# A change to a kernel

A Trainium2 kernel in raw Bass. Each change is traced through the code before it is run; then its result is given, and at the end why.

## The inputs

The reference program's inputs, by name, type and shape:

~~~text
x: float32 [32, 32, 512]
ctx_1024: float32 [32, 257, 512]
mask_Bx1xSxS2_bf1: bool [32, 1, 32, 257]
L0_xattn_Wq: float32 [512, 512]
L0_xattn_bq: float32 [512]
L0_xattn_Wk: float32 [512, 512]
L0_xattn_bk: float32 [512]
L0_xattn_Wv: float32 [512, 512]
L0_xattn_bv: float32 [512]
L0_xattn_Wo: float32 [512, 512]
L0_xattn_bo: float32 [512]
L0_xattn_rel_emb: float32 [2047, 16]
L0_attn_q_weight: float32 [512, 16, 32]
L0_attn_v_weight: float32 [512, 16, 32]
L0_attn_out_w: float32 [512, 512]
L0_attn_out_b: float32 [512]
L0_ffn_w_gate: int32 [1536, 512]
L0_ffn_w_up: int32 [1536, 512]
L0_ffn_w_down: int32 [512, 1536]
~~~

## The kernel

This version passes the check below. Parts that the changes do not touch are left out, as marked.

~~~python
import math
from contextlib import ExitStack
import concourse.bass as bass
from concourse import mybir
ALU = mybir.AluOpType
ACT = mybir.ActivationFunctionType
AX = mybir.AxisListType
F32 = mybir.dt.float32
F32R = mybir.dt.float32r
I32 = mybir.dt.int32
U8 = mybir.dt.uint8
P = 128
BANK = 512
Q32 = 32
HI, LO = 0, 1
# ... lines 16 to 19 left out
):
    NB, T, D = x.shape
    S = ctx_in.shape[1]
    HD = q_weight.shape[2]
    H = q_weight.shape[1]
    HID = w_gate.shape[0]
    DC = D // P
    G = H * HD // P
    HG = P // HD
    TOK = NB * T
    NT = TOK // P
# ... lines 31 to 33 left out
    NPAIR = NB // 2
    NJ = HID // P
# ... lines 36 to 38 left out
    INV = 1.0 / math.sqrt(HD)
    WSCALE = 1.0 / 127.0
    EPS = 1e-5
    assert (T, HD, D, S, NB) == (Q32, Q32, BANK, SF + 1, Q32) and RL <= 288
    RLP = 288
    rel_dram = nc.dram_tensor("rel_scratch", (H, RLP), F32, kind="Internal").ap()
    vtail_dram = nc.dram_tensor("vtail_scratch", (NB, D), F32, kind="Internal").ap()
    with ExitStack() as keep:
        def sb(name, shape, dt=F32, stack=keep):
            return stack.enter_context(nc.sbuf_tensor(name, shape, dt))
        def sem(name):
            return keep.enter_context(nc.semaphore(name))
        bank = [keep.enter_context(nc.psum_tensor(f"bank{i}", [P, BANK], F32)) for i in range(8)]
        ident = sb("ident", [P, P])
        blockmask = sb("blockmask", [P, P])
# ... lines 54 to 60 stand in the diff
        std = sb("std", [P, NT])
        r0 = sb("r0", [P, NT])
        r1 = sb("r1", [P, NT])
        r2 = sb("r2", [P, NT])
        rstd = sb("rstd", [P, NT])
        bqs = sb("bqs", [P, G])
# ... lines 67 to 81 stand in the diff
        qbd = sb("qbd", [P, 2, 2, G, P], F32R, ph1)
        qT = sb("qT", [P, G, TOK], F32, ph1)
        qtmp = sb("qtmp", [P, BANK], F32, ph1)
# ... lines 85 to 94 left out
        maskf_rel = maskf[:].rearrange("p b s -> p (b s)")[0:H, 0:RLP]
        xnT = oT[:].rearrange("p g t b -> p g (t b)")
        tail_nat = ctxn[:, 1, 0]
# ... lines 98 to 120 stand in the diff
        p2 = sb("p2", [P, H, Q32], F32, ph2)
        p2T = sb("p2T", [P, H, Q32], F32, ph2)
        m2 = sb("m2", [P, H], F32, ph2)
        s2 = sb("s2", [P, H], F32, ph2)
# ... lines 125 to 143 stand in the diff
        ctx_in_s = [sem(f"ctx_in{i}") for i in range(2)]
        vtail_in = sem("vtail_in")
        mask_in = sem("mask_in")
# ... lines 147 to 150 left out
        split_filled, hi_made, lo_made = sem("split_filled"), sem("hi_made"), sem("lo_made")
# ... lines 152 to 156 left out
        v_filled, v_made = sem("v_filled"), sem("v_made")
# ... lines 158 to 161 left out
        o_filled, o_moved = sem("o_filled"), sem("o_moved")
        qbd_made, bm_made, ktail_made = sem("qbd_made"), sem("bm_made"), sem("ktail_made")
        ln_step, ln_var, ln_std, xh_made, xh_used = (
            sem(n) for n in ("ln_step", "ln_var", "ln_std", "xh_made", "xh_used"))
# ... lines 166 to 171 stand in the diff
        xb_made = sem("xb_made")
        x2t_filled, x2t_made = sem("x2t_filled"), sem("x2t_made")
        q2_filled, q2_made = sem("q2_filled"), sem("q2_made")
        qn_filled, qn_made = sem("qn_filled"), sem("qn_made")
        dq_made, l_filled, l_read, e2_made, p2T_made, pbd_made = (
            sem(n) for n in ("dq_made", "l_filled", "l_read", "e2_made", "p2T_made", "pbd_made"))
        l2_made = sem("l2_made")
        q2bd_made = sem("q2bd_made")
        z_filled, z_moved = sem("z_filled"), sem("z_moved")
        dve2 = sem("dve2")
        y_filled, x2_made = sem("y_filled"), sem("x2_made")
        x3_filled, x3_hi, x3_lo = sem("x3_filled"), sem("x3_hi"), sem("x3_lo")
# ... lines 184 to 191 left out
        N0 = DC + DC + 2
# ... lines 193 to 198 left out
        def _(sp):
            def w_nat(w):
                return w.rearrange("(c p) n -> p c n", p=P)
            sp.dma_start(wk_nat, w_nat(wk)).then_inc(wk_in, 16)
            sp.dma_start(wv_nat, w_nat(wv)).then_inc(wv_in, 16)
            sp.dma_start(xres[:], x_bt).then_inc(x_in, 16)
# ... lines 205 to 210 stand in the diff
                                 ctx_in[2 * q + b, 0:SF, :].rearrange("(c p) m -> p c m", p=P)
                                 ).then_inc(ctx_in_s[par], 16)
# ... lines 213 to 223 left out
            sp.wait_ge(rel_out, 16)
            for t in range(T):
                src = bass.AP(rel_dram.tensor, T - 1 - t, [[RLP, HG], [HG * RLP, G], [1, S]])
                sp.dma_start(relbias[t:P:T, :, :], src).then_inc(relb_in, 16)
            sp.wait_ge(xt_filled, 8)
            for i in range(NT):
                for t in range(4):
                    sp.dma_start(xres[t * NB:(t + 1) * NB, i, :], x[:, 4 * i + t, :]).then_inc(xr_in, 16)
            sp.wait_ge(split_filled, 2 * DC + 1)
            sp.wait_ge(vt_out, 16)
            load_ctx(1, 1)
            sp.wait_ge(pads_made, 1)
            load_vtail(0)
            def step(p, par, ctx_more):
                if ctx_more:
                    wait_alone(sp, split_filled, N0 + 8 * p + 4)
                    load_ctx(p + 2, par)
                wait_alone(sp, bm_made, 2 * p + 2)
                load_mask(p + 1)
                wait_alone(sp, o_filled, 2 * p + 2)
                load_vtail(p + 1)
            step(0, 0, True)
            with sp.Fori(0, (NPAIR - 4) // 2) as it:
                for u in range(2):
# ... lines 248 to 267 stand in the diff
                        sp.wait_ge(wf_made, half * NJ + j - 1)
                    load_w(j, j)
                with sp.Fori(0, (NJ - 2) // 2) as it:
                    for u in range(2):
                        wait_alone(sp, wf_made, 2 * it + (half * NJ + u + 1))
                        load_w(2 * it + (u + 2), u)
            for half in range(2):
                for i in range(4):
                    k = 4 * half + i
                    sp.wait_ge(x3_made, k + 1)
# ... lines 278 to 280 left out
            sp.wait_ge(out_stored, 16 * 4 * NT)
        @block.gpsimd
        def _(pool):
            step_n = [0]
            def link(ins):
                step_n[0] += 1
                ins.then_inc(pool_step, 1)
                pool.wait_ge(pool_step, step_n[0])
# ... lines 289 to 299 left out
            for k in range(HG):
                link(pool.affine_select(out=eye32[:], in_=eye32[:], compare_op=ALU.not_equal, fill=1.0,
                                        base=-Q32 * k, pattern=[[-1, Q32]], channel_multiplier=1))
# ... lines 303 to 320 left out
            def prepare(q, first):
                if not first:
                    pool.wait_ge(s_filled, 8 * q)
                for b in range(2):
                    t3 = qtmp[:].rearrange("p (g h t) -> p g h t", g=G, h=HG)
                    for g in range(G):
                        src = qT[:, g, bass.ds((2 * q + b) * T, T)].unsqueeze(1).to_broadcast([P, HG, T])
# ... lines 328 to 340 left out
                wait_alone(pool, mask_in, 16 * 2 * HG * (q + 1))
                pool.tensor_scalar(maskf[:], masku[:], -1.0, 3.0e38, ALU.add, ALU.mult).then_inc(ktail_made, 1)
                wait_alone(pool, ktail_made, 2 * q + 1)
                pool.tensor_scalar(maskf[:], maskf[:], 4.0, None, ALU.mult).then_inc(ktail_made, 1)
# ... lines 345 to 352 left out
            pool.wait_ge(lo_made, N0)
            pool.wait_ge(relb_in, 16 * T)
# ... lines 355 to 377 stand in the diff
                    wait_alone(pool, fw_filled, 3 * n - 3)
                pool.tensor_copy(w_f[:, par], w_int[:, par]).then_inc(wf_made, 1)
# ... lines 380 to 386 left out
        def _(pe):
# ... lines 388 to 468 left out
            def scores(p, b, g, first):
                n = 4 * b + g
                if n == 0:
                    pe.wait_ge(lo_made, N0 + 8 * p + 8)
                    pe.wait_ge(qbd_made, p + 1)
                if not (first and n < 2):
                    pe.wait_ge(s_biased, 8 * p + n - 1)
                ins = mm3(bank[4 + n % 2][:, 0:SP_], lambda a: qbd[:, a, b, g, :],
                          lambda c: kT[:, c, g, b, :], True, True)
                ins.then_inc(s_filled, 1)
            def probs_turn(p, b, c, first):
                if c == 0:
                    pe.wait_ge(norm_done, 2 * p + b + 1)
                if not (first and b == 0 and c == 0):
                    pe.wait_ge(pt_made, 6 * p + 3 * b + c)
                for g in range(G):
                    ins = pe.transpose(bank[6][:, g * P:(g + 1) * P], Pn[:, b, g, c * P:(c + 1) * P], ident[:])
                ins.then_inc(pt_filled, 1)
            def attend(p, par, b, first):
                pe.wait_ge(pt_made, 6 * p + 3 * b + 3)
                if b == 0:
                    pe.wait_ge(v_made, 4 * p + 4)
                    vt_wait(p, par)
                if not (first and b == 0):
                    pe.wait_ge(o_moved, 2 * p + b)
                for g in range(G):
                    cols = slice(g * P, (g + 1) * P)
                    for c in range(3):
                        lhs = V[:, par, 2 * b + c, cols] if c < 2 else vtail[:, b, cols]
                        ins = pe.matmul(bank[7][:, cols], lhs, PT[:, b, c, cols], start=c == 0, stop=c == 2)
                ins.then_inc(o_filled, 1)
# ... lines 500 to 511 left out
            def step(p, par, first=False, more=True):
# ... lines 513 to 531 left out
                attend(p, par, 1, first)
            project(0, 0)
            step(0, 0, first=True)
# ... lines 535 to 588 stand in the diff
                    if n >= 2:
                        pe.wait_ge(q2_made, n - 1)
                    for k in range(DC):
# ... lines 592 to 622 stand in the diff
                for h in range(H):
                    g, r = divmod(h, HG)
                    ins = pe.matmul(bank[2][r * Q32:(r + 1) * Q32, g * P:(g + 1) * P],
# ... lines 626 to 648 stand in the diff
                k = 3 * n + w
                if not (isinstance(n, int) and k < 2):
# ... lines 651 to 670 left out
            def ffn_step(n, par, half, prev, first_down=False, more=True):
                if more:
                    weights(n + 1, 1 - par, 0)
                gate_up(n, par, half, 0, g_filled, g_made)
                if more:
                    weights(n + 1, 1 - par, 1)
                gate_up(n, par, half, 1, u_filled, h_made)
                if more:
# ... lines 679 to 691 stand in the diff
                        ffn_step(2 * it + (base + 2 + u), u, half, True)
                ffn_step(base + NJ - 2, 0, half, True)
                ffn_step(base + NJ - 1, 1, half, True, more=half == 0)
                down(base + NJ - 1, 1, False, True)
        @block.scalar
        def _(act):
            fill = 0
            for dst in (wkT, wvT):
                for k in range(DC):
                    act.wait_ge(split_filled, fill + 1)
                    act.copy(dst[:, HI, k, :], bank[fill % 2][:]).then_inc(hi_made, 1)
                    fill += 1
            act.wait_ge(split_filled, fill + 1)
            act.copy(ctailT[:, HI], bank[fill % 2][:].rearrange("p (k r) -> p k r", k=DC)).then_inc(hi_made, 1)
            fill += 1
            for k in range(DC):
                act.wait_ge(wq_filled, k + 1)
                act.copy(wqT[:, k, :], bank[2 + k % 2][:]).then_inc(wq_made, 1)
# ... lines 710 to 739 left out
            def exps(p, b):
                act.wait_ge(max_made, 2 * p + b + 1)
                for g in range(G):
                    act.activation(Pn[:, b, g, 0:S], Pn[:, b, g, 0:S], ACT.Exp, bias=nmax[:, b, g:g + 1],
                                   accum_out=ssum[:, b, g:g + 1]).then_inc(exp_done, 1)
            def out_move(p, b):
                act.wait_ge(o_filled, 2 * p + b + 1)
                for h in range(HG):
                    rows = slice(h * Q32, (h + 1) * Q32)
                    src = bank[7][rows, :].rearrange("p (g h t) -> p g h t", g=G, h=HG)[:, :, h, :]
                    ins = act.copy(oT[rows, :, :, bass.ds(2 * p + b, 1)], src.unsqueeze(3))
                ins.then_inc(o_moved, 1)
# ... lines 752 to 757 left out
            def step(p, par, more=True):
                if more:
                    for m in range(DC):
                        turn_hi(p + 1, m)
                    keys_hi(p + 1, 0)
                exps(p, 0)
                if more:
                    keys_hi(p + 1, 1)
                exps(p, 1)
                if more:
                    keys_hi(p + 1, 2)
                    keys_hi(p + 1, 3)
                    for i in range(4):
                        values_out(p + 1, 1 - par, i)
                out_move(p, 0)
                out_move(p, 1)
            act.wait_ge(pads_made, 2)
            step(0, 0)
# ... lines 776 to 836 stand in the diff
                if not (isinstance(n, int) and n < 1):
                    act.wait_ge(h_made, n)
                act.activation(sg[:], bank[2][:], ACT.Silu, scale=WSCALE).then_inc(g_made, 1)
                if more:
                    w_hi(n + 1, 1 - par, 1)
                act.wait_ge(h_made, n + 1)
# ... lines 843 to 851 stand in the diff
            ffn_step(2 * NJ - 1, 1, more=False)
        @block.vector
        def _(dve):
            ln_n = [0]
            xh_n = [0]
            def link(ins):
# ... lines 858 to 863 stand in the diff
                    ins = dve.bn_stats(stats[:, i, :], xres[:, i, :])
                link(ins)
                for i in tiles:
                    ins = dve.bn_aggr(mv[:, i, :], stats[:, i, :])
                link(ins)
# ... lines 869 to 879 stand in the diff
            fill = 0
            for dst in (wkT, wvT):
# ... lines 882 to 887 left out
            dve.tensor_tensor(ctailT[:, LO], bank[fill % 2][:].rearrange("p (k r) -> p k r", k=DC),
                              ctailT[:, HI].bitcast(F32), ALU.subtract).then_inc(lo_made, 1)
# ... lines 890 to 936 left out
            def step(p, first=False, more=True):
# ... lines 938 to 954 left out
                    probs_out(p, n)
            step(0, first=True)
# ... lines 957 to 982 stand in the diff
                ins.then_inc(dve2, 1)
# ... lines 984 to 1006 stand in the diff
                link2(dve.tensor_tensor(p2[:], e2[:], hs(rs2[:]), ALU.mult))
                if i:
# ... lines 1009 to 1030 stand in the diff
                                  ALU.subtract).then_inc(fw_lo, 1)
            def ffn_step(n, par, more=True):
                if more:
                    w_lo(n + 1, 1 - par, 0)
                    w_lo(n + 1, 1 - par, 1)
                dve.wait_ge(u_filled, n + 1)
                dve.wait_ge(g_made, n + 1)
                if not (isinstance(n, int) and n < 1):
                    dve.wait_ge(h_lo, n)
                dve.scalar_tensor_tensor(hf[:], bank[3][:], WSCALE, sg[:], ALU.mult, ALU.mult).then_inc(h_made, 1)
                dve.wait_ge(h_hi, n + 1)
                dve.tensor_tensor(hT[:, par, LO, :], hf[:], hT[:, par, HI, :].bitcast(F32), ALU.subtract
                                  ).then_inc(h_lo, 1)
                if more:
# ... lines 1045 to 1053 stand in the diff
                ffn_step(base + NJ - 1, 1, more=half == 0)
                dve.wait_ge(d_done, base + NJ)
                for t in range(4):
                    i = 4 * half + t
                    dve.scalar_tensor_tensor(xres[:, i, :], bank[4 + t][:], WSCALE, xres[:, i, :],
                                             ALU.mult, ALU.add).then_inc(x3_made, 1)
# ... lines 1060 to 1080 left out
~~~

## The check

Each version is built for the chip and then run in the instruction-level simulator with its race detector on. The run must end, and the outputs must be finite and agree with the reference within bounds. A version can fail by a data race, a semaphore race, a deadlock, NaN or inf, wrong values, a read of memory that it has not written, or a refusal by the build. The simulator fills memory that was never written with NaN and refuses most reads of bytes that still belong to an earlier tile. The race detector takes semaphore waits and drains, with what follows from them, as order. Queue order serves between TensorE's matmuls and transposes, except in the row-tile case below; on another engine it does not order a compute instruction's write after an earlier compute instruction's read, whatever the distance. It also counts as data races, when nothing orders them, two engines on one PSUM bank and 32-partition quadrant, reads included; two matmuls from different row tiles of one tiling mode into one bank and quadrant; and two Pool instructions in which different Q7 cores both read or both write the same 16 partitions, the cores being counted from each operand's start partition. A wait on an engine's compute instruction covers its earlier compute instructions. Most reads of SBUF or PSUM bytes last written under another tensor's name are refused, padding included.

## Change 1, to the kernel above

~~~diff
--- before.py
+++ after.py
@@ -54,7 +54,6 @@
         eye32 = sb("eye32", [P, Q32])
         halfneg = sb("halfneg", [P, P])
         xres = sb("xres", [P, NT, D])
-        oT = sb("oT", [P, G, T, NB])
         stats = sb("stats", [P, NT, 6])
         mv = sb("mv", [P, NT, 2])
         ve = sb("ve", [P, NT])
@@ -67,15 +66,18 @@
         bqc = sb("bqc", [P, G])
         bkc = sb("bkc", [P, G])
         bvc = sb("bvc", [P, G])
+        bo_bc = sb("bo_bc", [P, D])
+        ob_bc = sb("ob_bc", [P, D])
         ph1 = ExitStack()
         wkT = sb("wkT", [P, 2, DC, D], F32R, ph1)
         wvT = sb("wvT", [P, 2, DC, D], F32R, ph1)
+        ctxn = sb("ctxn", [P, 2, DC, D], F32, ph1)
+        V = sb("V", [P, 2, 4, D], F32, ph1)
+        oT = sb("oT", [P, G, T, NB], F32, ph1)
         relbias = sb("relbias", [P, G, S], F32, ph1)
         biasmask = sb("biasmask", [P, 2, G, S], F32, ph1)
-        ctxn = sb("ctxn", [P, 2, DC, D], F32, ph1)
         ctxT = sb("ctxT", [P, 2, DC, BANK], F32R, ph1)
         kT = sb("kT", [P, 2, G, 2, SP_], F32R, ph1)
-        V = sb("V", [P, 2, 4, D], F32, ph1)
         vtail = sb("vtail", [P, 2, D], F32, ph1)
         Pn = sb("Pn", [P, 2, G, SC], F32, ph1)
         PT = sb("PT", [P, 2, 3, BANK], F32, ph1)
@@ -98,23 +100,23 @@
         ctailT = ctxT[:, :, :, 0:P]
         ph1.close()
         ph2 = ExitStack()
-        wo_nat = sb("wo_nat", [P, DC, D], F32, ph2)
-        woT = sb("woT", [P, DC, D], F32, ph2)
-        qw = sb("qw", [P, DC, D], F32, ph2)
         vw = sb("vw", [P, DC, D], F32, ph2)
         ow_nat = sb("ow_nat", [P, DC, D], F32, ph2)
         owT = sb("owT", [P, DC, D], F32, ph2)
-        mbd = sb("mbd", [P, G, P], F32, ph2)
         w2 = sb("w2", [P, G, D], F32, ph2)
-        xn2T = sb("xn2T", [P, DC, TOK], F32, ph2)
-        xh = sb("xh", [P, 4, D], F32, ph2)
+        wo_nat = sb("wo_nat", [P, DC, D], F32, ph2)
+        qw = sb("qw", [P, DC, D], F32, ph2)
+        woT = sb("woT", [P, DC, D], F32, ph2)
+        xh_first = sb("xh_first", [P, 4, D], F32, ph2)
+        sb("over_oT", [P, G, TOK], F32, ph2)
         q2T = sb("q2T", [P, G, TOK], F32, ph2)
         q2n = sb("q2n", [P, NT, D], F32, ph2)
-        q2bd = sb("q2bd", [P, G, 4, HG, Q32], F32, ph2)
+        mbd = sb("mbd", [P, G, P], F32, ph2)
+        q2bd = sb("q2bd", [P, 2, G, 4, HG, Q32], F32, ph2)
         sq = sb("sq", [P, D], F32, ph2)
         qsq = sb("qsq", [P, H], F32, ph2)
-        hqsq = sb("hqsq", [P, H], F32, ph2)
-        dq = sb("dq", [P, H, Q32], F32, ph2)
+        hqsq = sb("hqsq", [P, 2, H], F32, ph2)
+        dq = sb("dq", [P, 2, H, Q32], F32, ph2)
         lg = sb("lg", [P, H, Q32], F32, ph2)
         lg2 = sb("lg2", [P, H, Q32], F32, ph2)
         e2 = sb("e2", [P, H, Q32], F32, ph2)
@@ -125,19 +127,22 @@
         rs2 = sb("rs2", [P, H], F32, ph2)
         pbd = sb("pbd", [P, H, 4, Q32], F32, ph2)
         zT = sb("zT", [P, G, P], F32, ph2)
-        bo_bc = sb("bo_bc", [P, D], F32, ph2)
-        ob_bc = sb("ob_bc", [P, D], F32, ph2)
+        w_int = sb("w_int", [P, 2, 3, D], I32, ph2)
+        w_f = sb("w_f", [P, 2, 3, D], F32, ph2)
         ph2.close()
+        oT2 = oT[:].rearrange("p g t b -> p g (t b)")
+        xn2T = oT2
+        xh = (xh_first, wo_nat)
         ph3 = ExitStack()
-        xh3 = sb("xh3", [P, 4, D], F32, ph3)
+        wT = sb("wT", [P, 2, 3, 2, D], F32R, ph3)
+        sb("over_w2", [P, G, D], F32, ph3)
         xn3T = sb("xn3T", [P, 2, DC, TOK], F32R, ph3)
-        w_int = sb("w_int", [P, 2, 3, D], I32, ph3)
-        w_f = sb("w_f", [P, 2, 3, D], F32, ph3)
-        wT = sb("wT", [P, 2, 3, 2, D], F32R, ph3)
+        xh3 = sb("xh3", [P, NT, D], F32, ph3)
         sg = sb("sg", [P, BANK], F32, ph3)
         hf = sb("hf", [P, BANK], F32, ph3)
         hT = sb("hT", [P, 2, 2, BANK], F32R, ph3)
         ph3.close()
+        bc_in = sem("bc_in")
         wk_in, wv_in, wq_in, x_in, tail_in, xr_in, bias_in = (
             sem(n) for n in ("wk_in", "wv_in", "wq_in", "x_in", "tail_in", "xr_in", "bias_in"))
         rel_in, rel_out, relb_in, vt_out = (sem(n) for n in ("rel_in", "rel_out", "relb_in", "vt_out"))
@@ -166,6 +171,7 @@
         ob_made = sem("ob_made")
         w_b_in = sem("w_b_in")
         w_in2 = sem("w_in2")
+        ow_in = sem("ow_in")
         wt_filled, wt_made = sem("wt_filled"), sem("wt_made")
         m_filled, m_made = sem("m_filled"), sem("m_made")
         r1_filled, x1_made = sem("r1_filled"), sem("x1_made")
@@ -205,6 +211,8 @@
             sp.wait_ge(zero_made, 1)
             sp.dma_start(tail_nat[0:NB, :], ctx_in[:, SF, :]).then_inc(tail_in, 16)
             sp.dma_start(wq_nat, w_nat(wq)).then_inc(wq_in, 16)
+            for dst, src in ((bo_bc, bo), (ob_bc, out_b)):
+                sp.dma_start(dst[:], src.rearrange("(o n) -> o n", o=1).to_broadcast([P, D])).then_inc(bc_in, 16)
             def load_ctx(q, par):
                 for b in range(2):
                     sp.dma_start(ctxn[:, par, 2 * b:2 * b + 2, :],
@@ -248,20 +256,20 @@
                     step(2 * it + 1 + u, (1 + u) % 2, True)
             step(NPAIR - 3, 1, True)
             step(NPAIR - 2, 0, False)
-            sp.wait_ge(o_moved, 2 * NPAIR)
+            last = NPAIR - 1
+            sp.wait_ge(split_filled, N0 + 8 * last + 8)
             sp.dma_start(wo_nat[:], w_nat(wo)).then_inc(w_b_in, 16)
+            sp.wait_ge(v_filled, 4 * last + 4)
+            sp.dma_start(ow_nat[:], w_nat(out_w)).then_inc(ow_in, 16)
             sp.dma_start(qw[:], q_weight.rearrange("(c p) h d -> p c (h d)", p=P)).then_inc(w_in2, 16)
             sp.dma_start(vw[:], v_weight.rearrange("(c p) h d -> p c (h d)", p=P)).then_inc(w_in2, 16)
-            sp.dma_start(ow_nat[:], w_nat(out_w)).then_inc(w_in2, 16)
-            sp.dma_start(bo_bc[:], bo.rearrange("(o n) -> o n", o=1).to_broadcast([P, D])).then_inc(w_in2, 16)
-            sp.dma_start(ob_bc[:], out_b.rearrange("(o n) -> o n", o=1).to_broadcast([P, D])).then_inc(w_in2, 16)
+            sp.wait_ge(o_filled, 2 * NPAIR)
             def load_w(j, par):
                 sp.dma_start(w_int[:, par, 0, :], w_gate[bass.ds(j * P, P), :]).then_inc(wi_in[par], 16)
                 sp.dma_start(w_int[:, par, 1, :], w_up[bass.ds(j * P, P), :]).then_inc(wi_in[par], 16)
                 sp.dma_start(w_int[:, par, 2, :].rearrange("p (c k) -> p c k", c=DC),
                              w_down[:, bass.ds(j * P, P)].rearrange("(c p) k -> p c k", p=P)
                              ).then_inc(wi_in[par], 16)
-            sp.wait_ge(x2_made, NT)
             for half in range(2):
                 for j in range(2):
                     if half:
@@ -355,23 +363,31 @@
             prepare(0, True)
             with pool.Fori(1, NPAIR) as q:
                 prepare(q, False)
+            for i in range(NT):
+                if i == 0:
+                    pool.wait_ge(xr_in, 16 * 4 * NT)
+                    pool.wait_ge(bc_in, 32)
+                pool.tensor_tensor(xres[:, i, :], xres[:, i, :], bo_bc[:], ALU.add).then_inc(xb_made, 1)
             pool.wait_ge(o_moved, 2 * NPAIR)
             pool.memset(q2bd[:], 0.0).then_inc(zero_made, 1)
             pool.memset(pbd[:], 0.0).then_inc(zero_made, 1)
             pool.wait_ge(zero_made, 3)
-            pool.wait_ge(xr_in, 16 * 4 * NT)
-            pool.wait_ge(w_in2, 16 * 5)
-            for i in range(NT):
-                pool.tensor_tensor(xres[:, i, :], xres[:, i, :], bo_bc[:], ALU.add).then_inc(xb_made, 1)
             for i in range(NT):
                 pool.wait_ge(q2_made, 4 * (i // 4) + 4)
-                if i:
-                    pool.wait_ge(l_filled, i)
+                if i >= 2:
+                    pool.wait_ge(l_filled, i - 1)
                 src = q2T[:, :, i * P:(i + 1) * P].rearrange("p g (n s) -> p g n s", n=4)
                 for h in range(HG):
-                    ins = pool.tensor_copy(q2bd[h * Q32:(h + 1) * Q32, :, :, h, :],
+                    ins = pool.tensor_copy(q2bd[h * Q32:(h + 1) * Q32, i % 2, :, :, h, :],
                                            src[h * Q32:(h + 1) * Q32])
                 ins.then_inc(q2bd_made, 1)
+                if i == 3:
+                    pool.wait_ge(xh_made, 2 * NT)
+                    pool.wait_ge(q2bd_made, 4)
+                    for j in range(NT):
+                        pool.tensor_tensor(xres[:, j, :], xres[:, j, :], ob_bc[:], ALU.add).then_inc(xb_made, 1)
+                    pool.wait_ge(xb_made, 2 * NT)
+            pool.wait_ge(q2bd_made, NT)
             def convert(n, j2, half, par):
                 pool.wait_ge(wi_in[par], 48 * j2 + 48 * (half * NJ // 2 + 1))
                 if not (isinstance(n, int) and n < 2):
@@ -535,54 +551,64 @@
             with pe.Fori(0, (NPAIR - 2) // 2) as it:
                 for u in range(2):
                     step(2 * it + 1 + u, (1 + u) % 2)
-            step(NPAIR - 1, 1, more=False)
-            pe.wait_ge(o_moved, 2 * NPAIR)
-            wt = 0
-            pe.wait_ge(w_b_in, 16)
-            for k in range(DC):
-                if k >= 2:
-                    pe.wait_ge(wt_made, k - 1)
+            last = NPAIR - 1
+            def turn_weight(n):
+                nat, k = (wo_nat, ow_nat)[n // DC], n % DC
+                if k == 0:
+                    pe.wait_ge((w_b_in, ow_in)[n // DC], 16)
+                if n >= 2:
+                    pe.wait_ge(wt_made, n - 1)
                 for c in range(DC):
-                    ins = pe.transpose(bank[k % 2][:, c * P:(c + 1) * P], wo_nat[:, c, k * P:(k + 1) * P], ident[:])
+                    ins = pe.transpose(bank[n % 2][:, c * P:(c + 1) * P], nat[:, c, k * P:(k + 1) * P], ident[:])
                 ins.then_inc(wt_filled, 1)
-            pe.wait_ge(wt_made, DC)
+            for g in range(G):
+                scores(last, 0, g, False)
+            turn_weight(0)
+            turn_weight(1)
+            for g in range(G):
+                scores(last, 1, g, False)
+            turn_weight(2)
+            turn_weight(3)
+            for c in range(3):
+                probs_turn(last, 0, c, False)
+                turn_weight(4 + c)
+            probs_turn(last, 1, 0, False)
+            turn_weight(7)
+            probs_turn(last, 1, 1, False)
+            attend(last, 1, 0, False)
+            probs_turn(last, 1, 2, False)
+            pe.wait_ge(w_in2, 32)
+            for g in range(G):
+                cols = slice(g * P, (g + 1) * P)
+                for k in range(DC):
+                    ins = pe.matmul(bank[2][:, cols], vw[:, k, cols], qw[:, k, cols], start=k == 0, stop=k == DC - 1)
+            ins.then_inc(m_filled, 1)
+            attend(last, 1, 1, False)
+            pe.wait_ge(m_made, 1)
+            for g in range(G):
+                pe.wait_ge(wt_made, 2 * DC + max(g - 1, 0))
+                ins = pe.matmul(bank[g % 2][:], mbd[:, g, :], owT[:, g, :], start=True, stop=True)
+                ins.then_inc(wt_filled, 1)
             pe.wait_ge(ob_made, 4)
-            oTf = oT[:].rearrange("p g t b -> p g (t b)")
             for i in range(NT):
                 if i >= 2:
                     pe.wait_ge(x1_made, i - 1)
                 for k in range(DC):
-                    ins = pe.matmul(bank[2 + i % 2][:], oTf[:, k, i * P:(i + 1) * P], woT[:, k, :],
+                    ins = pe.matmul(bank[2 + i % 2][:], oT2[:, k, i * P:(i + 1) * P], woT[:, k, :],
                                     start=k == 0, stop=k == DC - 1)
                 ins.then_inc(r1_filled, 1)
-            pe.wait_ge(w_in2, 16 * 5)
-            for k in range(DC):
-                pe.wait_ge(wt_made, DC + k - 1)
-                for c in range(DC):
-                    ins = pe.transpose(bank[k % 2][:, c * P:(c + 1) * P], ow_nat[:, c, k * P:(k + 1) * P], ident[:])
-                ins.then_inc(wt_filled, 1)
-            for g in range(G):
-                for k in range(DC):
-                    cols = slice(g * P, (g + 1) * P)
-                    ins = pe.matmul(bank[4][:, cols], vw[:, k, cols], qw[:, k, cols], start=k == 0, stop=k == DC - 1)
-            ins.then_inc(m_filled, 1)
-            pe.wait_ge(m_made, 1)
-            pe.wait_ge(wt_made, 2 * DC)
-            for g in range(G):
-                pe.wait_ge(wt_made, 2 * DC + g - 1)
-                ins = pe.matmul(bank[g % 2][:], mbd[:, g, :], owT[:, g, :], start=True, stop=True)
-                ins.then_inc(wt_filled, 1)
-            pe.wait_ge(x1_made, NT)
-            for half in range(2):
+            pe.wait_ge(wt_made, 3 * DC)
+            def turn_x2(half):
+                pe.wait_ge(xh_made, 8 + 4 * half + 4)
                 for k in range(DC):
                     n = DC * half + k
-                    pe.wait_ge(xh_made, 8 + 4 * half + 4)
                     if n >= 2:
                         pe.wait_ge(x2t_made, n - 1)
                     for c in range(4):
-                        ins = pe.transpose(bank[2 + n % 2][:, c * P:(c + 1) * P],
-                                           xh[:, c, k * P:(k + 1) * P], ident[:])
+                        ins = pe.transpose(bank[n % 2][:, c * P:(c + 1) * P],
+                                           xh[half][:, c, k * P:(k + 1) * P], ident[:])
                     ins.then_inc(x2t_filled, 1)
+            def queries2(half):
                 pe.wait_ge(x2t_made, 4 * half + 4)
                 for g in range(G):
                     n = G * half + g
@@ -592,31 +618,32 @@
                         ins = pe.matmul(bank[5 + n % 2][:], qw[:, k, g * P:(g + 1) * P],
                                         xn2T[:, k, half * BANK:(half + 1) * BANK], start=k == 0, stop=k == DC - 1)
                     ins.then_inc(q2_filled, 1)
-                for c in range(4):
-                    i = 4 * half + c
-                    pe.wait_ge(q2_made, 4 * half + 4)
-                    if i >= 1:
-                        pe.wait_ge(qn_made, i)
-                    for g in range(G):
-                        ins = pe.transpose(bank[7][:, g * P:(g + 1) * P], q2T[:, g, i * P:(i + 1) * P], ident[:])
-                    ins.then_inc(qn_filled, 1)
-            pe.wait_ge(wt_made, 3 * DC)
-            pe.wait_ge(m_made, 1)
-            for i in range(NT):
+            def turn_q2(i):
+                pe.wait_ge(q2_made, 4 * (i // 4) + 4)
+                if i >= 2:
+                    pe.wait_ge(qn_made, i - 1)
+                for g in range(G):
+                    ins = pe.transpose(bank[(4, 7)[i % 2]][:, g * P:(g + 1) * P],
+                                       q2T[:, g, i * P:(i + 1) * P], ident[:])
+                ins.then_inc(qn_filled, 1)
+            def logits2(i):
                 pe.wait_ge(dq_made, i + 1)
                 pe.wait_ge(q2bd_made, i + 1)
+                if i == 0:
+                    pe.wait_ge(x2t_made, 8)
                 if i >= 2:
                     pe.wait_ge(l_read, i - 1)
                 L = bank[i % 2]
-                pe.matmul(L[:], halfneg[:], dq[:].rearrange("p h s -> p (h s)"), start=True, stop=False,
+                pe.matmul(L[:], halfneg[:], dq[:, i % 2].rearrange("p h s -> p (h s)"), start=True, stop=False,
                           skip_group_check=True)
                 for n in range(4):
                     for g in range(G):
                         ins = pe.matmul(L[n * Q32:(n + 1) * Q32, g * P:(g + 1) * P],
                                         q2T[:, g, i * P + n * Q32:i * P + (n + 1) * Q32],
-                                        q2bd[:, g, n].rearrange("p h s -> p (h s)"),
+                                        q2bd[:, i % 2, g, n].rearrange("p h s -> p (h s)"),
                                         start=False, stop=g == G - 1, skip_group_check=True)
                 ins.then_inc(l_filled, 1)
+            def attend2(i):
                 pe.wait_ge(pbd_made, i + 1)
                 if i >= 1:
                     pe.wait_ge(z_moved, i)
@@ -626,23 +653,44 @@
                                     q2n[:, i, h * HD:(h + 1) * HD], pbd[:, h].rearrange("p n t -> p (n t)"),
                                     start=True, stop=True, skip_group_check=True)
                 ins.then_inc(z_filled, 1)
+            def project2(i):
                 pe.wait_ge(z_moved, i + 1)
+                if i == 0:
+                    pe.wait_ge(qn_made, NT)
                 if i >= 2:
                     pe.wait_ge(x2_made, i - 1)
                 for g in range(G):
                     ins = pe.matmul(bank[3 + i % 2][:], zT[:, g, :], w2[:, g, :], start=g == 0, stop=g == G - 1)
                 ins.then_inc(y_filled, 1)
-            pe.wait_ge(x2_made, NT)
-            for half in range(2):
-                for k in range(DC):
-                    n = DC * half + k
-                    pe.wait_ge(xh_made, 16 + 4 * half + 4)
-                    if n >= 2:
-                        pe.wait_ge(x3_lo, n - 1)
+            turn_x2(0)
+            queries2(0)
+            turn_x2(1)
+            for i in range(4):
+                turn_q2(i)
+            queries2(1)
+            logits2(0)
+            logits2(1)
+            for i in range(4, 8):
+                turn_q2(i)
+            for i in range(NT):
+                attend2(i)
+                if i + 2 < NT:
+                    logits2(i + 2)
+                project2(i)
+            def turn_x3(half):
+                pe.wait_ge(xh_made, 16 + 4 * half + 4)
+                if half == 0:
+                    pe.wait_ge(q2_made, 8)
+                else:
+                    pe.wait_ge(x2_made, NT)
+                    pe.wait_ge(x3_lo, 4)
+                for k in range(DC):
+                    if half == 0 and k >= 2:
+                        pe.wait_ge(x3_lo, k - 1)
+                    b = bank[4 + k] if half else bank[5 + k % 2]
                     for c in range(4):
-                        ins = pe.transpose(bank[n % 2][:, c * P:(c + 1) * P], xh3[:, c, k * P:(k + 1) * P], ident[:])
+                        ins = pe.transpose(b[:, c * P:(c + 1) * P], xh3[:, 4 * half + c, k * P:(k + 1) * P], ident[:])
                     ins.then_inc(x3_filled, 1)
-            pe.wait_ge(x3_lo, 8)
             def weights(n, par, w, first=False):
                 if w == 0:
                     pe.wait_ge(wf_made, n + 1)
@@ -679,13 +727,21 @@
                     weights(n + 1, 1 - par, 2)
                 if prev:
                     down(n - 1, 1 - par, first_down, False)
+            turn_x3(0)
+            pe.wait_ge(l_read, NT)
+            pe.wait_ge(z_moved, NT)
+            pe.wait_ge(x2_made, NT)
             for w in range(3):
                 weights(0, 0, w)
+            pe.wait_ge(x3_lo, 4)
             for half in range(2):
                 base = half * NJ
+                ffn_step(base, 0, half, False)
                 if half:
                     pe.wait_ge(x3_made, 4)
-                ffn_step(base, 0, half, False)
+                else:
+                    turn_x3(1)
+                    pe.wait_ge(x3_lo, 8)
                 ffn_step(base + 1, 1, half, True, first_down=True)
                 with pe.Fori(0, (NJ - 4) // 2) as it:
                     for u in range(2):
@@ -776,61 +832,82 @@
             with act.Fori(0, (NPAIR - 2) // 2) as it:
                 for u in range(2):
                     step(2 * it + 1 + u, (1 + u) % 2)
-            step(NPAIR - 1, 1, more=False)
-            for k in range(DC):
-                act.wait_ge(wt_filled, k + 1)
-                act.copy(woT[:, k, :], bank[k % 2][:]).then_inc(wt_made, 1)
-            for k in range(DC):
-                act.wait_ge(wt_filled, DC + k + 1)
-                act.copy(owT[:, k, :], bank[k % 2][:]).then_inc(wt_made, 1)
-            for g in range(G):
-                act.wait_ge(wt_filled, 2 * DC + g + 1)
-                act.copy(w2[:, g, :], bank[g % 2][:]).then_inc(wt_made, 1)
-            for half in range(2):
-                act.wait_ge(ln_var, 2 + half)
+            last = NPAIR - 1
+            def weight_out(n):
+                dst, k = (woT, owT, w2)[n // DC], n % DC
+                act.wait_ge(wt_filled, n + 1)
+                act.copy(dst[:, k, :], bank[n % 2][:]).then_inc(wt_made, 1)
+            weight_out(0)
+            weight_out(1)
+            exps(last, 0)
+            weight_out(2)
+            weight_out(3)
+            exps(last, 1)
+            for n in range(4, 8):
+                weight_out(n)
+            out_move(last, 0)
+            out_move(last, 1)
+            for n in range(8, 12):
+                weight_out(n)
+            def sqrt_(half, n):
+                act.wait_ge(ln_var, n)
                 act.activation(std[:, 4 * half:4 * half + 4], ve[:, 4 * half:4 * half + 4], ACT.Sqrt
                                ).then_inc(ln_std, 1)
+            def x2t_out(half):
                 for k in range(DC):
                     n = DC * half + k
                     act.wait_ge(x2t_filled, n + 1)
-                    act.copy(xn2T[:, k, half * BANK:(half + 1) * BANK], bank[2 + n % 2][:]).then_inc(x2t_made, 1)
+                    act.copy(xn2T[:, k, half * BANK:(half + 1) * BANK], bank[n % 2][:]).then_inc(x2t_made, 1)
+            def q2_out(half):
                 for g in range(G):
                     n = G * half + g
                     act.wait_ge(q2_filled, n + 1)
                     act.copy(q2T[:, g, half * BANK:(half + 1) * BANK], bank[5 + n % 2][:]).then_inc(q2_made, 1)
-                for c in range(4):
-                    i = 4 * half + c
-                    act.wait_ge(qn_filled, i + 1)
-                    act.copy(q2n[:, i, :], bank[7][:]).then_inc(qn_made, 1)
+            def qn_out(i):
+                act.wait_ge(qn_filled, i + 1)
+                act.copy(q2n[:, i, :], bank[(4, 7)[i % 2]][:]).then_inc(qn_made, 1)
+            def z_out(i):
+                act.wait_ge(z_filled, i + 1)
+                if i >= 1:
+                    act.wait_ge(y_filled, i)
+                act.copy(zT[:].rearrange("p g c -> p (g c)"), bank[2][:]).then_inc(z_moved, 1)
+            def x3_out(half):
+                for k in range(DC):
+                    n = DC * half + k
+                    act.wait_ge(x3_filled, n + 1)
+                    b = bank[4 + k] if half else bank[5 + k % 2]
+                    act.copy(xn3T[:, HI, k, half * BANK:(half + 1) * BANK], b[:]).then_inc(x3_hi, 1)
+            sqrt_(0, 2)
+            sqrt_(1, 3)
+            x2t_out(0)
+            q2_out(0)
+            x2t_out(1)
+            for i in range(4):
+                qn_out(i)
+            q2_out(1)
+            for i in range(4, 8):
+                qn_out(i)
             act.wait_ge(zero_made, 3)
             for i in range(NT):
                 act.wait_ge(l2_made, i + 1)
                 act.activation(e2[:], lg2[:], ACT.Exp, scale=2.0 * INV).then_inc(e2_made, 1)
+                if i >= 1:
+                    z_out(i - 1)
                 act.wait_ge(p2T_made, i + 1)
-                if i >= 1:
-                    act.wait_ge(z_filled, i)
                 for n in range(4):
                     rows = slice(n * Q32, (n + 1) * Q32)
                     ins = act.copy(pbd[rows, :, n, :], p2T[rows, :, :])
                 ins.then_inc(pbd_made, 1)
-                act.wait_ge(z_filled, i + 1)
-                if i >= 1:
-                    act.wait_ge(y_filled, i)
-                act.copy(zT[:].rearrange("p g c -> p (g c)"), bank[2][:]).then_inc(z_moved, 1)
-            for n in range(8):
-                half, k = divmod(n, DC)
-                if k == 0:
-                    act.wait_ge(ln_var, 4 + half)
-                    act.activation(std[:, 4 * half:4 * half + 4], ve[:, 4 * half:4 * half + 4], ACT.Sqrt
-                                   ).then_inc(ln_std, 1)
-                act.wait_ge(x3_filled, n + 1)
-                act.copy(xn3T[:, HI, k, half * BANK:(half + 1) * BANK], bank[n % 2][:]).then_inc(x3_hi, 1)
+                if i == 5:
+                    sqrt_(0, 4)
+            z_out(NT - 1)
+            x3_out(0)
             def w_hi(n, par, w):
                 act.wait_ge(fw_filled, 3 * n + w + 1)
                 if w == 2 and not (isinstance(n, int) and n < 2):
                     act.wait_ge(d_done, n - 1)
                 act.copy(wT[:, par, w, HI, :], bank[(3 * par + w) % 2][:]).then_inc(fw_hi, 1)
-            def ffn_step(n, par, more=True):
+            def ffn_step(n, par, more=True, turned=False):
                 if more:
                     w_hi(n + 1, 1 - par, 0)
                 act.wait_ge(g_filled, n + 1)
@@ -843,9 +920,14 @@
                 act.copy(hT[:, par, HI, :], hf[:]).then_inc(h_hi, 1)
                 if more:
                     w_hi(n + 1, 1 - par, 2)
+                if turned:
+                    x3_out(1)
             for w in range(3):
                 w_hi(0, 0, w)
-            with act.Fori(0, (2 * NJ - 2) // 2) as it:
+            sqrt_(1, 5)
+            ffn_step(0, 0, turned=True)
+            ffn_step(1, 1)
+            with act.Fori(1, NJ - 1) as it:
                 for u in range(2):
                     ffn_step(2 * it + u, u)
             ffn_step(2 * NJ - 2, 0)
@@ -858,6 +940,12 @@
                 ln_n[0] += 1
                 ins.then_inc(ln_step, 1)
                 dve.wait_ge(ln_step, ln_n[0])
+            def newton(r):
+                link(dve.reciprocal(r0[:, r], std[:, r]))
+                link(dve.tensor_tensor(r1[:, r], r0[:, r], r0[:, r], ALU.mult))
+                link(dve.tensor_tensor(r2[:, r], r1[:, r], ve[:, r], ALU.mult))
+                link(dve.tensor_scalar(r1[:, r], r2[:, r], -0.5, 1.5, ALU.mult, ALU.add))
+                link(dve.tensor_tensor(rstd[:, r], r1[:, r], r0[:, r], ALU.mult))
             def layernorm(tiles, dst, slot, stds):
                 lo, n = tiles[0], len(tiles)
                 for i in tiles:
@@ -869,11 +957,7 @@
                 r = slice(lo, lo + n)
                 dve.tensor_scalar(ve[:, r], mv[:, r, 1], EPS, None, ALU.add).then_inc(ln_var, 1)
                 dve.wait_ge(ln_std, stds)
-                link(dve.reciprocal(r0[:, r], std[:, r]))
-                link(dve.tensor_tensor(r1[:, r], r0[:, r], r0[:, r], ALU.mult))
-                link(dve.tensor_tensor(r2[:, r], r1[:, r], ve[:, r], ALU.mult))
-                link(dve.tensor_scalar(r1[:, r], r2[:, r], -0.5, 1.5, ALU.mult, ALU.add))
-                link(dve.tensor_tensor(rstd[:, r], r1[:, r], r0[:, r], ALU.mult))
+                newton(r)
                 for i in tiles:
                     dve.tensor_scalar(dst[:, i - slot, :], xres[:, i, :], mv[:, i, 0:1], rstd[:, i:i + 1],
                                       ALU.subtract, ALU.mult).then_inc(xh_made, 1)
@@ -957,26 +1041,34 @@
             with dve.Fori(1, NPAIR - 1) as p:
                 step(p)
             step(NPAIR - 1, more=False)
+            dve.wait_ge(m_filled, 1)
+            dve.scalar_tensor_tensor(mbd[:], bank[2][:].rearrange("p (g c) -> p g c", g=G), INV,
+                                     blockmask[:].unsqueeze(1).to_broadcast([P, G, P]), ALU.mult, ALU.mult
+                                     ).then_inc(m_made, 1)
             dve.wait_ge(o_moved, 2 * NPAIR)
-            oTf = oT[:].rearrange("p g t b -> p g (t b)")
             for g in range(G):
-                dve.tensor_scalar(oTf[:, g, :], oTf[:, g, :], bvc[:, g:g + 1], None, ALU.add).then_inc(ob_made, 1)
+                dve.tensor_scalar(oT2[:, g, :], oT2[:, g, :], bvc[:, g:g + 1], None, ALU.add).then_inc(ob_made, 1)
+            def ln_tiles(half, dst, stds):
+                lo = 4 * half
+                for i in range(lo, lo + 4):
+                    ins = dve.bn_aggr(mv[:, i, :], stats[:, i, :])
+                link(ins)
+                r = slice(lo, lo + 4)
+                dve.tensor_scalar(ve[:, r], mv[:, r, 1], EPS, None, ALU.add).then_inc(ln_var, 1)
+                dve.wait_ge(ln_std, stds)
+                newton(r)
+                for i in range(lo, lo + 4):
+                    dve.tensor_scalar(dst[:, i - lo, :], xres[:, i, :], mv[:, i, 0:1], rstd[:, i:i + 1],
+                                      ALU.subtract, ALU.mult).then_inc(xh_made, 1)
             for i in range(NT):
                 dve.wait_ge(r1_filled, i + 1)
                 dve.wait_ge(xb_made, i + 1)
                 dve.tensor_tensor(xres[:, i, :], bank[2 + i % 2][:], xres[:, i, :], ALU.add).then_inc(x1_made, 1)
-            dve.wait_ge(m_filled, 1)
-            dve.scalar_tensor_tensor(mbd[:], bank[4][:].rearrange("p (g c) -> p g c", g=G), INV,
-                                     blockmask[:].unsqueeze(1).to_broadcast([P, G, P]), ALU.mult, ALU.mult
-                                     ).then_inc(m_made, 1)
-            dve.wait_ge(x1_made, NT)
-            layernorm(range(0, 4), xh, 0, 2)
-            dve.wait_ge(x2t_filled, 4)
-            layernorm(range(4, 8), xh, 4, 3)
-            dve.wait_ge(xh_made, 2 * NT)
-            for i in range(NT):
-                ins = dve.tensor_tensor(xres[:, i, :], xres[:, i, :], ob_bc[:], ALU.add)
-            ins.then_inc(xb_made, 1)
+                dve.wait_ge(x1_made, i + 1)
+                link(dve.bn_stats(stats[:, i, :], xres[:, i, :]))
+                if i == 3:
+                    ln_tiles(0, xh_first, 2)
+            ln_tiles(1, wo_nat, 3)
             steps = [0]
             def link2(ins):
                 steps[0] += 1
@@ -984,23 +1076,34 @@
                 dve.wait_ge(dve2, steps[0])
             def hs(ap):
                 return ap.unsqueeze(2).to_broadcast([P, H, Q32])
-            def gram_side(i):
+            def norms(i):
                 dve.wait_ge(qn_made, i + 1)
                 link2(dve.tensor_tensor(sq[:], q2n[:, i, :], q2n[:, i, :], ALU.mult))
                 link2(dve.tensor_reduce(qsq[:], sq[:].rearrange("p (h d) -> p h d", h=H), AX.X, ALU.add))
-                if i:
-                    dve.wait_ge(l_filled, i)
-                dve.tensor_tensor(dq[:], hs(qsq[:]), eye32[:].unsqueeze(1).to_broadcast([P, H, Q32]), ALU.mult
-                                  ).then_inc(dq_made, 1)
-                link2(dve.tensor_scalar(hqsq[:], qsq[:], -0.5, None, ALU.mult))
+                if i >= 2:
+                    dve.wait_ge(l_filled, i - 1)
+                dve.tensor_tensor(dq[:, i % 2], hs(qsq[:]), eye32[:].unsqueeze(1).to_broadcast([P, H, Q32]),
+                                  ALU.mult).then_inc(dq_made, 1)
+                link2(dve.tensor_scalar(hqsq[:, i % 2], qsq[:], -0.5, None, ALU.mult))
+            def block2_out(i):
+                dve.wait_ge(y_filled, i + 1)
+                dve.wait_ge(xb_made, NT + i + 1)
+                dve.tensor_tensor(xres[:, i, :], bank[3 + i % 2][:], xres[:, i, :], ALU.add).then_inc(x2_made, 1)
+                dve.wait_ge(x2_made, i + 1)
+                link(dve.bn_stats(stats[:, i, :], xres[:, i, :]))
+            norms(0)
+            norms(1)
             for i in range(NT):
-                gram_side(i)
                 dve.wait_ge(l_filled, i + 1)
-                ins = dve.tensor_tensor(lg[:], bank[i % 2][:].rearrange("p (h s) -> p h s", h=H), hs(hqsq[:]), ALU.add)
-                ins.then_inc(l_read, 1)
+                dve.tensor_tensor(lg[:], bank[i % 2][:].rearrange("p (h s) -> p h s", h=H), hs(hqsq[:, i % 2]),
+                                  ALU.add).then_inc(l_read, 1)
                 dve.wait_ge(l_read, i + 1)
                 link2(dve.tensor_reduce(m2[:], lg[:], AX.X, ALU.max))
                 dve.tensor_tensor(lg2[:], lg[:], hs(m2[:]), ALU.subtract).then_inc(l2_made, 1)
+                if i + 2 < NT:
+                    norms(i + 2)
+                if i >= 1:
+                    block2_out(i - 1)
                 dve.wait_ge(e2_made, i + 1)
                 link2(dve.tensor_reduce(s2[:], e2[:], AX.X, ALU.add))
                 link2(dve.reciprocal(rs2[:], s2[:]))
@@ -1009,22 +1112,17 @@
                     dve.wait_ge(pbd_made, i)
                 dve.transpose(p2T[:].rearrange("p h s -> p (h s)"), p2[:].rearrange("p h s -> p (h s)")
                               ).then_inc(p2T_made, 1)
-                dve.wait_ge(y_filled, i + 1)
-                dve.wait_ge(xb_made, NT + 1)
-                dve.tensor_tensor(xres[:, i, :], bank[3 + i % 2][:], xres[:, i, :], ALU.add).then_inc(x2_made, 1)
-            dve.wait_ge(x2_made, NT)
-            dve.wait_ge(y_filled, NT)
-            layernorm(range(0, 4), xh3, 0, 4)
-            ln3 = []
-            for n in range(4):
-                dve.wait_ge(x3_hi, n + 1)
-                dve.tensor_tensor(xn3T[:, LO, n, 0:BANK], bank[n % 2][:], xn3T[:, HI, n, 0:BANK].bitcast(F32),
-                                  ALU.subtract).then_inc(x3_lo, 1)
-            layernorm(range(4, 8), xh3, 4, 5)
-            for n in range(4):
-                dve.wait_ge(x3_hi, 4 + n + 1)
-                dve.tensor_tensor(xn3T[:, LO, n, BANK:], bank[n % 2][:], xn3T[:, HI, n, BANK:].bitcast(F32),
-                                  ALU.subtract).then_inc(x3_lo, 1)
+                if i == 5:
+                    ln_tiles(0, xh3[:, 0:4], 4)
+            block2_out(NT - 1)
+            def x3_low(half):
+                cols = slice(half * BANK, (half + 1) * BANK)
+                for k in range(DC):
+                    b = bank[4 + k] if half else bank[5 + k % 2]
+                    dve.wait_ge(x3_hi, 4 * half + k + 1)
+                    dve.tensor_tensor(xn3T[:, LO, k, cols], b[:], xn3T[:, HI, k, cols].bitcast(F32),
+                                      ALU.subtract).then_inc(x3_lo, 1)
+            x3_low(0)
             def w_lo(n, par, w):
                 dve.wait_ge(fw_hi, 3 * n + w + 1)
                 dve.tensor_tensor(wT[:, par, w, LO, :], bank[(3 * par + w) % 2][:], wT[:, par, w, HI, :].bitcast(F32),
@@ -1045,9 +1143,14 @@
                     w_lo(n + 1, 1 - par, 2)
             for w in range(3):
                 w_lo(0, 0, w)
+            ln_tiles(1, xh3[:, 4:8], 5)
             for half in range(2):
                 base = half * NJ
-                with dve.Fori(0, (NJ - 2) // 2) as it:
+                ffn_step(base, 0)
+                if half == 0:
+                    x3_low(1)
+                ffn_step(base + 1, 1)
+                with dve.Fori(1, NJ // 2 - 1) as it:
                     for u in range(2):
                         ffn_step(2 * it + (base + u), u)
                 ffn_step(base + NJ - 2, 0)
~~~

### Trace

1. Hunks in order.
- keep: `oT` leaves, `bo_bc` and `ob_bc` join.
- ph1: `ctxn`, `V`, `oT` move directly behind `wvT`.
- ph2: reordered; `xh_first`, `over_oT`, `w_int`, `w_f` added; `q2bd`, `hqsq`, `dq` doubled; `xn2T` becomes a view of `oT`; `xh = (xh_first, wo_nat)`.
- ph3: `wT` first, spacer `over_w2`, `xh3` grows to NT tiles.
- New semaphores `bc_in`, `ow_in`.
- SP: early bias broadcasts; weight loads wait on `split_filled`, `v_filled`; `load_w` waits on `o_filled` instead of `x2_made`.
- Pool: bias adds move here; `q2bd` slot `i % 2`.
- PE: last step unrolled with `turn_weight` (banks 0, 1); M matmul in bank 2; `turn_q2` banks 4/7; `turn_x3` banks 5/6 and 4 to 7.
- ACT, DVE: matching reorder; `ln_tiles`, `norms`, `block2_out`, `x3_low`.

2. Constants. D=512, DC=4, TOK=1024, NT=8, NPAIR=16, HG=4. `ob_made, 4` and bank columns `g * P` give G=4, H=16. N0=10, last=15.

3. Layout per partition, from the end of keep, in KiB.
- ph1: wkT 0-16, wvT 16-32, ctxn 32-48, V 48-64 (parity 0 at 48-56, parity 1 at 56-64), oT 64-80, relbias from 80.
- ph2: vw 0, ow_nat 8, owT 16, w2 24, wo_nat 32, qw 40, woT 48, xh_first 56, over_oT 64-80, q2T 80, q2n 96, mbd 112, q2bd 114-130, sq 130-132, small, dq about 132-136, lg, lg2, e2, p2, p2T to about 146.5, pbd to 154.5, zT to 156.5, w_int to 168.5, w_f to 180.5.
- ph3: wT 0-24, over_w2 24-32, xn3T 32-64, xh3 64-80, sg 80, hf 82, hT 84-92.
- keep: xres 16, two broadcasts 4, three 0.5 tiles, small columns: about 22.5. ph2 total about 203, just over 5 below the 208 usable. ph1 grows by 4 net (oT only moves); its total needs SP_ and SC, which are left out.

4. Weight loads over ph1. `wo_nat` (32-40) overlays ctxn parity 0, `qw` (40-48) parity 1. Both follow `sp.wait_ge(split_filled, N0 + 8 * last + 8)` = 138, the last PE fill of pair 15. The passing wait `N0 + 8 * p + 4` frees ctxn after four fills, so 138 covers them. `vw`, `ow_nat` overlay wkT, after 138 and `v_filled` 64. ACT's `owT` and `w2` overlay wvT; `weight_out(4)` waits `wt_filled` 5, a PE instruction after all projections of pair 15. Closed by that wait.

5. `woT` over V parity 0. Its last reader is `attend(14, 0, 1)`, queued on PE before `turn_weight(0)`; `weight_out(0)` waits `wt_filled` 1, which covers earlier PE instructions. Pair 15 uses parity 1, which `xh_first` overlays; DVE writes it after `r1_filled` 4, later than `attend(last, 1, 1)`. Ordered.

6. Banks 0/1 for `turn_weight(0)`: `scores` n=0 waits `lo_made` 138, after the last read of the split fills. The M matmul into bank 2 follows `w_b_in`-era PE work and `attend(last,1,0)` with `v_made` 64. Which banks the values use is left out.

7. Does `w_int` (about 156.5-168.5) hit live ph1 data? The load follows `o_filled` 32, after all scores, `pt_made` 96 and the last attend. `pt_made` follows the exps and normalisation. Pool's `prepare(15)` is covered through `qbd_made`; its mask ops through the bias chain, which is left out. `w_f` is written after `q2bd_made` 8. No conflict shown.

8. Name check on `oT`. `over_oT` is never written, so `oT2` reads see bytes under `oT`. `xn2T` writes `oT` after `x2t_filled` 1, which follows all r1 matmuls on PE. `queries2` reads under `oT`. `xh3` overlays these bytes; DVE writes it at i=5, after `l_filled`, past `queries2(1)`. `w2` survives under `over_w2`.

9. `xh[1] = wo_nat`: DVE's `ln_tiles(1, wo_nat, 3)` follows `r1_filled` 8, after PE read `wo_nat`. `turn_x2(1)` waits `xh_made` 16. `xn3T` (32-64) overlays wo_nat, qw, woT, xh_first; written after `x3_filled` 1, after all their PE readers.

10. `wT` over vw, ow_nat, owT: `w_hi` waits `fw_filled`, long after their PE reads. `sg`, `hf`, `hT` over q2T: PE reads end at `logits2(7)`; Pool reads end at `q2bd_made` 8, which `logits2(7)` waited. Closed.

11. r1 matmul i=0 into bank 2: DVE's `mbd` read is covered by `m_made` 1. `project2` bank 3: r1 reads finish before `xh_made` 16; bank 4 needs `qn_made` NT, waited at i=0. `turn_q2(1)` bank 7: `o_moved` 32 through `ob_made`. `turn_x2(0)` banks 0/1: `wt_made` 12. `logits2(0)` waits `x2t_made` 8.

12. `turn_x3(0)` banks 5/6: `q2_made` 8. `x3_low` reads after `x3_hi`, so ACT and DVE never share a bank. `turn_x3(1)` banks 4 to 7: `x2_made` 8, `x3_lo` 4; `down` follows `x3_lo` 8.

13. `pbd`: the removed `act.wait_ge(z_filled, i)` returns inside `z_out(i - 1)`, before the copies. `e2` rewrite at i+1: ACT waited `p2T_made` i+1, after DVE's reads of e2. `lg2` rewrite at i+1: DVE waited `e2_made` i+1. `lg` rewrite at i+1: its reader `lg2` subtract is covered by `e2_made` via `l2_made`.

14. `norms`. `hqsq[:, i % 2]` written by `norms(i + 2)` after `l_read` i+1. `qsq` rewrite: last reader `dq` product carries `dq_made`, unwaited, but the following `link2` on the `hqsq` op covers it. `dq` slot waits `l_filled` i-1.

15. `xb_made`. Pool gives 1 to 8, then 9 to 16 in order. The second adds wait `xh_made` 16, after the DVE reads of `xres`. `block2_out(i)` waits NT+i+1. Pool's repeated reads of `bo_bc` use the same cores on the same partitions. The first `xres` adds wait `xr_in` 512 and `bc_in` 32, a full count.

16. Pool `q2bd` copies: source and destination start at the same partition `h * Q32`. Counted from the start partition, cores 0/1 write each quadrant. The memset wrote quadrants 1 to 3 with other cores but is ordered by `zero_made` 3. Iteration i and i+2 use the same cores. The reads of `q2T` match likewise. `xres` adds touch other tensors.

17. `std`/`ve`. `sqrt_(1, 3)` precedes `x2t_out(0)` on ACT; `ln_var` 3 needs `r1_filled` 8, which PE issues before `turn_x2`. No cycle. `sqrt_(0, 4)` at i=5 follows pbd 5; DVE raises `ln_var` 4 after `p2T_made` 6, having run `block2_out` 0 to 4. `sqrt_(1, 5)` follows `w_hi(0,*)`; DVE's `w_lo(0,*)` precede `ln_tiles(1)`. Consistent.

18. Deadlock in the middle phase. PE `logits2(0)` needs `norms(0)` (`qn_made` 1) and `q2bd_made` 1: available. ACT `q2_out(1)` precedes `qn_out(4)`, matching PE. `project2(0)` needs `z_out(0)`, behind exp i=1, needing `l_filled` 2: already given. `logits2(i+2)` needs `norms(i+2)`, issued in DVE iteration i. Pool at i=3 waits `xh_made` 16, already met.

19. FFN. PE `ffn_step(0)` runs `weights(1, 1, 2)` before `turn_x3(1)`; ACT `x3_out(1)` and DVE `x3_low(1)` follow their step 0. `Fori(1, NJ - 1)` covers n=2 to 2NJ-3; DVE covers base+2 to base+NJ-3. In half 1, `down` waits `x3_made` 4 before touching banks 4 to 7.

20. Weighing. No printed line leaves an unordered pair, a miscount or a cycle. The riskiest access is the early `w_int` load over the tail of ph1, closed by `sp.wait_ge(o_filled, 2 * NPAIR)`; next come SBUF space and the omitted last-step waits. The forecast is a pass.

Verdict before the run: it passes the check (chance of passing: 57 in 100).

### Result

The version passed the check.

## Why change 1 passed

A near version read memory that it had not written, or went out of bounds:

~~~text
RuntimeError: Attempt to read data for sbuf tensor oT2 (id: 54) accessed memory that's potentially conflicting with
  - oT (line 48, 
~~~

From that version to this one:

~~~diff
--- before.py
+++ after.py
@@ -109,5 +109,5 @@
         woT = sb("woT", [P, DC, D], F32, ph2)
         xh_first = sb("xh_first", [P, 4, D], F32, ph2)
-        oT2 = sb("oT2", [P, G, TOK], F32, ph2)
+        sb("over_oT", [P, G, TOK], F32, ph2)
         q2T = sb("q2T", [P, G, TOK], F32, ph2)
         q2n = sb("q2n", [P, NT, D], F32, ph2)
@@ -131,4 +131,5 @@
         w_f = sb("w_f", [P, 2, 3, D], F32, ph2)
         ph2.close()
+        oT2 = oT[:].rearrange("p g t b -> p g (t b)")
         xn2T = oT2
         xh = (xh_first, wo_nat)
@@ -383,6 +384,9 @@
                 if i == 3:
                     pool.wait_ge(xh_made, 2 * NT)
+                    pool.wait_ge(q2bd_made, 4)
                     for j in range(NT):
                         pool.tensor_tensor(xres[:, j, :], xres[:, j, :], ob_bc[:], ALU.add).then_inc(xb_made, 1)
+                    pool.wait_ge(xb_made, 2 * NT)
+            pool.wait_ge(q2bd_made, NT)
             def convert(n, j2, half, par):
                 pool.wait_ge(wi_in[par], 48 * j2 + 48 * (half * NJ // 2 + 1))
~~~

The fragile place is the attention output crossing from ph1 into ph2. ScalarE's `out_move` writes it under the name `oT`, 64 to 80 KiB past the end of keep. ph2 reaches that offset after eight 8 KiB tensors, `vw` to `xh_first`.

`sb("over_oT", [P, G, TOK], F32, ph2)` reserves those 16 KiB and is never accessed. `oT2 = oT[:].rearrange("p g t b -> p g (t b)")` keeps every ph2 access to these bytes under `oT`. The deciding rule is the check's: most reads of SBUF or PSUM bytes last written under another tensor's name are refused.

The near version declared `oT2 = sb("oT2", [P, G, TOK], F32, ph2)` over the same bytes. Its message refuses a read of `oT2` as conflicting with `oT`. The message names no instruction; the reader is likely `dve.tensor_scalar(oT2[:, g, :], oT2[:, g, :], bvc[:, g:g + 1], None, ALU.add)`, the first read after `dve.wait_ge(o_moved, 2 * NPAIR)`. That wait orders the access in both versions, so the refusal concerns the name, not timing; the chip was not run.

Before the change, `oT` lived in keep and was read through the view `oTf`. The spacer `over_w2` uses the same device for `w2`; `xh = (xh_first, wo_nat)` only reuses a ph2 tensor under its own name.

The trace in hindsight. Step 8 decided it, with step 3's offsets, which recount correctly. Step 14 is false in "last reader `dq` product": the last reader of `qsq` is the following `tensor_scalar(hqsq[:, i % 2], qsq[:], ...)`, whose `link2` orders the rewrite, so the conclusion stands. Step 1 is loose in "bias adds move here": only the `ob_bc` adds came from DVE, while the `bo_bc` adds were on Pool before and only run earlier. Step 16 gives a wrong reason in "`xres` adds touch other tensors": the check's Pool rule goes by cores and partitions, not by tensors, and the copies on cores 0 and 1 write partitions that other cores write in the 128-partition adds. The waits on `q2bd_made` 4, `xb_made` 16 and `q2bd_made` 8, which the near version lacks, order the copies against those adds and against `convert`. Step 20 ranked the `w_int` load as riskiest; the near run failed instead on the `oT` name.

Steps 3 (ph1 total), 6 (banks of the values) and 7 (mask chain) rested on left-out lines. The pass settles these for the build and the simulator: space suffices, and neither the bank 2 matmul nor the early `w_int` load raced.

To carry over. When a raw Bass change moves a tensor into a phase that closes while its data is still needed, check that no tensor of the next phase is written over those bytes while they are needed, and that reads of them go through a view of the tensor under whose name they were last written.
